# A change to a kernel

A Trainium2 kernel in raw Bass. Each change is traced through the code before it is run; then its result is given, and at the end why.

## The inputs

The reference program's inputs, by name, type and shape:

~~~text
L0_attn_x: float32 [4, 2048, 256]
L0_attn_Wq_down: float32 [256, 1024]
L0_attn_Wk_down: float32 [256, 1024]
L0_attn_Wv_down: float32 [256, 1024]
L0_attn_Wq_up_c: float32 [64, 8]
L0_attn_Wq_up_e: float32 [64, 8]
L0_attn_Wk_up_c: float32 [64, 8]
L0_attn_Wk_up_e: float32 [64, 8]
L0_attn_Wv_up: float32 [64, 16]
L0_attn_Wc: float32 [256, 256]
L0_ffn_Wr: float32 [256, 8]
L0_ffn_br: float32 [8]
L0_ffn_W1: float32 [8, 256, 512]
L0_ffn_b1: float32 [8, 512]
L0_ffn_W2: float32 [8, 512, 256]
L0_ffn_b2: float32 [8, 256]
~~~

## The kernel

This version passes the check below. Parts that the changes do not touch are left out, as marked.

~~~python
from contextlib import ExitStack
import math
import concourse.bass as bass
from concourse import mybir
P = 128
B, T, C = 4, 2048, 256
H, L, DH = 16, 64, 16
DHE = DH // 2
E, F = 8, 512
EPS = 1e-5
TB = 512
TILES = TB // P
CH = T // TB
NB = B * CH
QT = T // P
CC = C // P
HP = H // 2
GH = 4
HG = H // GH
# ... lines 20 to 23 left out
TOP = 2
# ... lines 25 to 29 left out
AX = mybir.AxisListType
# ... lines 31 to 33 left out
I32 = mybir.dt.int32
RSQRT_MAGIC = float(0x5F3759DF)
class Steps:
    def __init__(self, engine, sem, base=0):
        self.engine, self.sem, self.base, self.n = engine, sem, base, 0
    def done(self, instruction):
        instruction.then_inc(self.sem, 1)
        self.n += 1
        self.engine.wait_ge(self.sem, self.base + self.n)
def row_stats(nc, steps, x, stats, mv):
    for j in range(TILES):
        last = nc.vector.bn_stats(stats[:, j, :], x[:, j, :])
    steps.done(last)
    for j in range(TILES):
        last = nc.vector.bn_aggr(mv[:, j, :], stats[:, j, :])
# ... lines 49 to 57 left out
        steps.done(nc.vector.scalar_tensor_tensor(out=tmp[:, :], in0=tmp[:, :], scalar=-0.5, in1=var[:, :],
                                                  op0=ALU.mult, op1=ALU.mult))
        steps.done(nc.vector.scalar_tensor_tensor(out=rstd, in0=tmp[:, :], scalar=1.5, in1=rstd,
                                                  op0=ALU.add, op1=ALU.mult))
# ... lines 62 to 77 left out
        def sb(name, shape, dt):
            return ctx.enter_context(nc.sbuf_tensor(name, shape, dt))
        def sem(name):
            return ctx.enter_context(nc.semaphore(name))
        def bank(name):
            return ctx.enter_context(nc.psum_tensor(name, [P, 512], F32))
        ident = sb("ident1", [P, P], F32)
# ... lines 85 to 93 left out
        xn = sb("xn", [P, 2, TILES, C], F32)
# ... lines 95 to 97 left out
        rstd = sb("rstd", [P, 2, 2 * TILES], F32)
        shift = sb("shift", [P, 2, 2 * TILES], F32)
# ... lines 100 to 122 left out
        scale_made = sem("scale_made1")
        dve_step = sem("dve_step1")
        xn_made = sem("xn_made1")
# ... lines 126 to 143 left out
        block = ctx.enter_context(nc.Block())
# ... lines 145 to 218 left out
            def normalise(n):
                act.wait_ge(scale_made, n // 2 + 1)
                if n >= 2:
                    act.wait_ge(xt_turned, CC * (n - 1) + PRIMED)
                for j in range(TILES):
                    at = n % 2 * TILES + j
                    last = nc.scalar.activation(xn[:, n % 2, j, :], xin[:, n % XAHEAD, j, :], ACT.Identity,
                                                scale=rstd[:, n // 2 % 2, at:at + 1],
                                                bias=shift[:, n // 2 % 2, at:at + 1])
                last.then_inc(xn_made, 1)
# ... lines 229 to 383 left out
STACK = 3 * DH
ROWS = STACK + PARTS
HALF_ROWS = 64
EARLY = 12
# ... lines 388 to 396 left out
STEP_LOW = [max(0, kt - c * TILES) * P for _, c, kt in STEP_LIST]
# ... lines 398 to 402 left out
    groups, at = [], 0
# ... lines 404 to 413 left out
    for i, (w, late) in enumerate(turns):
        tiles = range(EARLY, QT) if late else range(EARLY)
# ... lines 416 to 422 left out
    plan, mode, issued, tile_free = [], "rows", 0.0, [0.0, 0.0]
    vector = scalar = pool = 0.0
    taken, exp_end = [0.0] * SLOTS, [0.0] * 2
    outs, exp_done, masked, rows = [], [], {}, {}
# ... lines 427 to 460 left out
            drained = issued if m == mode == "rows" else max(tile_free)
# ... lines 462 to 510 left out
def attend(nc, parts_dram, v_dram, w1, w2, minus_dram, y_dram, split_dram):
# ... lines 512 to 522 left out
    with ExitStack() as ctx:
        def sb(name, shape, dt):
            return ctx.enter_context(nc.sbuf_tensor(name, shape, dt))
        def sem(name):
            return ctx.enter_context(nc.semaphore(name))
# ... lines 528 to 534 left out
        ident = sb("ident2", [P, P], F32)
# ... lines 536 to 545 left out
        ps_m = [ctx.enter_context(nc.psum_tensor(f"ps_m{i}", [P, 2, 512], F32)) for i in range(SLOTS)]
# ... lines 547 to 576 left out
        block = ctx.enter_context(nc.Block())
# ... lines 578 to 636 left out
        def _(pool):
# ... lines 638 to 663 left out
            for s, (w, c, kt) in enumerate(STEP_LIST):
# ... lines 665 to 667 left out
                for pair in range(2):
# ... lines 669 to 671 left out
                    nc.gpsimd.affine_select(out=tile, in_=tile, compare_op=ALU.is_ge, fill=0.0, base=0,
                                            pattern=[[0, 2], [1, P]], channel_multiplier=-1).then_inc(masked, 1)
# ... lines 674 to 677 left out
        def _(act):
# ... lines 679 to 681 left out
            for par in range(2):
                rows = slice(par * HALF_ROWS + STACK, par * HALF_ROWS + ROWS)
                act.dma_start(k_st[rows, :, :, :].bitcast(F32).rearrange("p u a n -> p (u a) n"),
                              ones[:, :].unsqueeze(1).broadcast_to([PARTS, BUFS * 2, T])).then_inc(ones_placed, 16)
# ... lines 686 to 710 left out
        def _(dve):
# ... lines 712 to 727 left out
            for e, ring in plan_with_ring():
# ... lines 729 to 732 left out
                elif e[0] == "chain":
                    lo, n = (EARLY, QT - EARLY) if e[2] else (0, EARLY)
# ... lines 735 to 738 left out
                elif e[0] == "turn_max":
# ... lines 740 to 747 left out
                    nc.vector.tensor_tensor(out=minus_rows[0:n, 1, :], in0=bank[0:n, 0, 0:P],
                                            in1=minus_rows[0:n, 0, :].bitcast(F32),
                                            op=ALU.subtract).then_inc(piece_taken, 1)
                elif e[0] == "turn_out":
                    c, made = e[1] % 2, e[1] // 2
                    src = ps_m[slot][:, 0, :].rearrange("p (j h d) -> p j h d", j=TILES, h=GH)
                    dve.wait_ge(piece_made, ring + 1)
                    nc.vector.reciprocal(rec[:, c, :, :], src[:, :, :, DH]).then_inc(rec_made, 1)
# ... lines 756 to 758 left out
                    nc.vector.tensor_tensor(out=y_sb[:, c, :, :, :], in0=src[:, :, :, 0:DH],
                                            in1=rec[:, c, :, :].unsqueeze(3).broadcast_to([P, TILES, GH, DH]),
                                            op=ALU.mult).then_inc(piece_taken, 1)
        @block.tensor
        def _(pe):
# ... lines 764 to 769 left out
            for e, ring in plan_with_ring():
                slot = ring % SLOTS
                if e[0] == "scores":
# ... lines 773 to 782 left out
                    for i, (s, h) in enumerate(GROUPS[k]):
                        w, c, kt = STEP_LIST[s]
                        lo = STEP_LOW[s]
# ... lines 786 to 790 left out
                elif e[0] == "sum":
# ... lines 792 to 794 left out
                    lo = STEP_LOW[s]
# ... lines 796 to 808 left out
                else:
# ... lines 810 to 827 left out
                    elif e[0] == "turn_max":
                        n = GH * (QT - EARLY if e[2] else EARLY)
                        pe.wait_ge(minus_made, turn_number(e[1], e[2]) + 1)
                        mm = nc.tensor.transpose(ps_m[slot][0:n, 0, 0:P], minus[:, 0:n], ident[:, :])
                    else:
                        pe.wait_ge(out_copied, e[1] + 1)
                        for j in range(TILES):
                            mm = nc.tensor.transpose(ps_m[slot][:, 0, j * P:(j + 1) * P],
# ... lines 836 to 852 stand in the diff
        def sem(name):
            return ctx.enter_context(nc.semaphore(name))
        def bank(name):
            return ctx.enter_context(nc.psum_tensor(name, [P, 512], F32))
        ident = sb("ident3", [P, P])
# ... lines 858 to 865 left out
        x1 = sb("x1", [P, 2, TILES, C])
        xn = sb("xn3", [P, 2, TILES, C])
# ... lines 868 to 872 left out
        shift = sb("shift3", [P, 2, TILES])
        var = sb("var3", [P, TILES])
        rstd = sb("rstd3", [P, 2, TILES])
# ... lines 876 to 878 left out
        ones_b = sb("ones_b", [P, P], BF16)
        above_b = sb("above_b", [P, P], BF16)
        pattern = sb("pattern", [P, P, WORDS], I32)
# ... lines 882 to 888 left out
        hot = sb("hot", [P, 2, TILES, TOP, E], BF16)
        away = sb("away", [P, TILES])
# ... lines 891 to 896 stand in the diff
        ps_x = [bank(f"ps_x{i}") for i in range(2)]
        ps_r = bank("ps_r")
        ps_l = bank("ps_l")
        ps_c = bank("ps_c")
        ident_made = sem("ident_made3")
        weights_in = sem("weights_in3")
# ... lines 903 to 908 stand in the diff
        turned_copied = sem("turned_copied")
        mixed = sem("mixed")
# ... lines 911 to 914 left out
        scale_made = sem("scale_made")
        xn_made = sem("xn_made3")
# ... lines 917 to 920 left out
        hot_made = sem("hot_made")
        counted = sem("counted")
        counts_read = sem("counts_read")
# ... lines 924 to 928 left out
        pattern_made = sem("pattern_made")
        prefilled = sem("prefilled")
# ... lines 931 to 936 stand in the diff
            if of_x:
# ... lines 938 to 940 left out
            return before + (2 if 1 <= steps <= NB else 0)
        @block.sync
        def _(sp):
# ... lines 944 to 947 left out
            def load_chunks(k):
# ... lines 949 to 954 stand in the diff
            load_y(1)
# ... lines 956 to 961 left out
            for n in range(NB):
                if n + YB < NB:
# ... lines 964 to 979 stand in the diff
        def _(pool):
            make_identity(nc, pool, ident, ident_made)
            nc.gpsimd.memset(ones_f[:, :], 1.0).then_inc(masks_made, 1)
            nc.gpsimd.memset(ones_b[:, :], 1.0).then_inc(masks_made, 1)
            pool.wait_ge(masks_made, 2)
            for out, src in ((above_f, ones_f), (above_b, ones_b)):
                nc.gpsimd.affine_select(out=out[:, :], in_=src[:, :], compare_op=ALU.is_ge, fill=0.0, base=-1,
                                        pattern=[[1, P]], channel_multiplier=-1).then_inc(masks_made, 1)
            def scatter(n):
                pool.wait_ge(entries_made, n + 1)
                pool.wait_ge(slots_made, n + 1)
                for i in range(TOP):
                    for j in range(n * TILES, (n + 1) * TILES):
# ... lines 993 to 999 stand in the diff
        @block.scalar
        def _(act):
            act.dma_start(numbers[:, :], tile_numbers).then_inc(numbers_in, 16)
            at = 0
            def copy_turned(to):
                nonlocal at
                for a in range(CC):
                    act.wait_ge(rows_turned, at + 1)
                    nc.scalar.copy(to[:, a, :], ps_t[at % 3][:, :]).then_inc(turned_copied, 1)
                    at += 1
            def normalise(n):
# ... lines 1011 to 1030 stand in the diff
                if n == 0:
                    act.wait_ge(mixed, 2)
                    copy_turned(yt)
                if 1 <= n <= NB:
                    normalise(n - 1)
# ... lines 1036 to 1043 left out
                if 1 <= n <= NB:
                    act.wait_ge(routed, n)
                    if n > 1:
# ... lines 1047 to 1053 stand in the diff
            reduce = nc.vector.tensor_reduce
            by_token = [P, TILES, E]
            setup = Steps(dve, set_step)
            dve.wait_ge(numbers_in, 16)
            setup.done(ts(pattern[:, :, 0], numbers[:, 0:P], 1.0, float(B * T), ALU.mult, ALU.add))
            setup.done(nc.vector.memset(pattern[:, :, 1:WORDS].bitcast(F32), 0.0))
# ... lines 1060 to 1068 stand in the diff
                last = ts(lane[:, j:j + 1], ps_c[:, 0:1], float(TILES), float(j), ALU.mult, ALU.add)
            setup.done(last)
            for j in range(TILES):
                last = ts(ids[:, :].rearrange("p (n j) -> p n j", j=TILES)[:, :, j], numbers[:, 0:NB], float(TB),
                          lane[:, j:j + 1], ALU.mult, ALU.add)
# ... lines 1074 to 1082 left out
            def next_gate(instruction):
                instruction.then_inc(gate_step, 1)
                gate.n += 1
            def after_norm():
                dve.wait_ge(norm_step, norm.n)
            def after_gate():
                dve.wait_ge(gate_step, gate.n)
# ... lines 1090 to 1112 left out
            def gate_hot(m, i):
                after_gate()
                return tt(out=hot[:, m % 2, :, i, :], in0=score[:, :, :],
                          in1=top[:, :].unsqueeze(2).broadcast_to(by_token), op=ALU.is_equal)
            for n in range(NB + 2):
                normal, m = n < NB, n - 2
                logits = ps_l[:, 0:TILES * E].rearrange("p (j e) -> p j e", e=E)
# ... lines 1120 to 1126 stand in the diff
                        tt(out=x1[:, n % 2, 2 * i:2 * i + 2, :],
                           in0=ps_x[i][:, :].rearrange("p (j d) -> p j d", j=2),
                           in1=x_in[n % XB][:, 2 * i:2 * i + 2, :], op=ALU.add).then_inc(x1_made, 1)
# ... lines 1130 to 1144 left out
                if normal:
                    after_norm()
                    if n >= 2:
                        dve.wait_ge(xn_made, n - 1)
# ... lines 1149 to 1182 left out
                if m >= 0:
                    tt(out=away[:, :], in0=best[1][:, :], in1=best[0][:, :], op=ALU.subtract).then_inc(away_made, 1)
                    gate_rank()
                if normal:
                    newton_scale()
                if m >= 0:
                    gate_top()
# ... lines 1190 to 1199 stand in the diff
                    newton_scale()
                if m >= 0:
                    after_gate()
                    next_gate(nc.vector.reciprocal(share[:, :], whole[:, :]))
                if normal:
                    newton_update(n % 2)
                if m >= 0:
                    after_gate()
                    tokens = slice(m * TILES, (m + 1) * TILES)
                    nc.vector.tensor_copy(entry[:, tokens, 0, 1].bitcast(F32), share[:, :])
                    tt(out=entry[:, tokens, 1, 1].bitcast(F32), in0=ratio[:, :], in1=share[:, :],
                       op=ALU.mult).then_inc(entries_made, 1)
                if normal:
# ... lines 1213 to 1235 stand in the diff
                    nc.vector.tensor_copy(slots[:, m * TILES:(m + 1) * TILES, :], slot[:, :, :]
                                          ).then_inc(slots_made, 1)
                    dve.wait_ge(counts_read, m + 1)
        @block.tensor
        def _(pe):
# ... lines 1241 to 1275 left out
            def turn_logits(n):
# ... lines 1277 to 1279 left out
                for j in range(TILES):
                    last = nc.tensor.transpose(ps_l[:, j * E:(j + 1) * E], by_expert[:, j * P:(j + 1) * P],
                                               ident[0:E, 0:E])
                last.then_inc(logits_turned, 1)
            def count(n):
                pe.wait_ge(hot_made, n + 1)
# ... lines 1286 to 1298 stand in the diff
            nc.tensor.matmul(ps_c[:, 0:1], above_f[:, :], ones_f[:, 0:1], start=True, stop=True
                             ).then_inc(lanes_counted, 1)
# ... lines 1301 to 1304 left out
            for n in range(NB + 2):
                if n + 1 < NB:
                    mix_heads(n + 1)
                if 1 <= n <= NB:
                    pe.wait_ge(xn_made, n)
# ... lines 1310 to 1313 left out
                    turn_y(n + 2)
                if 1 <= n <= NB:
# ... lines 1316 to 1374 stand in the diff
        def sb(name, shape, dt=F32):
            return ctx.enter_context(nc.sbuf_tensor(name, shape, dt))
        def sem(name):
            return ctx.enter_context(nc.semaphore(name))
        def banks(name):
            return [ctx.enter_context(nc.psum_tensor(f"{name}{i}", [P, 512], F32)) for i in range(2)]
# ... lines 1381 to 1400 stand in the diff
        table_step = sem("table_step")
# ... lines 1402 to 1410 stand in the diff
        h_summed = sem("h_summed")
        h_made = sem("h_made")
        h_turned = sem("h_turned")
        h_hi_made = sem("h_hi_made")
        h_lo_made = sem("h_lo_made")
        y_summed = sem("y_summed")
# ... lines 1417 to 1423 stand in the diff
                if s >= LISTS:
# ... lines 1425 to 1432 stand in the diff
            sp.wait_ge(listed_rows, 16 * NT * TOP)
            for s in range(LISTS):
                load(s)
            for s in range(LISTS, TILE_COUNT):
# ... lines 1437 to 1525 stand in the diff
                dve.wait_ge(x_hi_made, s + 1)
                nc.vector.tensor_tensor(out=x_lo[:, s % 2, :], in0=ps_x[s % 2][:, 0:C],
                                        in1=x_hi[:, s % 2, :].bitcast(F32), op=ALU.subtract).then_inc(x_lo_made, 1)
            def add_bias(s, e):
                dve.wait_ge(h_summed, s + 1)
                nc.vector.tensor_tensor(out=h[:, s % 2, :], in0=ps_h[s % 2][:, :],
                                        in1=b1_sb[:, bass.ds(e, 1), :].rearrange("p a n -> p (a n)"),
                                        op=ALU.add).then_inc(h_made, 1)
            def low_hidden(s):
                dve.wait_ge(h_hi_made, s + 1)
                nc.vector.scalar_tensor_tensor(out=h_lo[:, s % 2, :], in0=ps_t[s % 2][:, :], scalar=0.0,
                                               in1=h_hi[:, s % 2, :].bitcast(F32), op0=ALU.max,
                                               op1=ALU.subtract).then_inc(h_lo_made, 1)
            def add_second_bias(s, e):
                dve.wait_ge(y_summed, s + 1)
                if s >= YBUFS:
                    dve.wait_ge(z_made, s - YBUFS + 1)
# ... lines 1543 to 1558 stand in the diff
            es = experts_at(dve, expert_of, 0)
            low_rows(0)
            dve.wait_ge(biases_in, 32)
# ... lines 1562 to 1567 left out
            for s in range(TILE_COUNT):
                if s % 2 == 0:
                    es = experts_at(dve, expert_of, s)
                if s + 2 < TILE_COUNT:
                    add_bias(s + 2, es[s % 2 + 2])
# ... lines 1573 to 1595 stand in the diff
                if s >= 2:
                    pe.wait_ge(h_made, s - 1)
                for a in range(CC):
                    chunk = bass.ds(e * CC + a, 1)
# ... lines 1600 to 1612 left out
            def second_layer(s, e):
                pe.wait_ge(h_lo_made, s + 1)
                if s >= 2:
                    pe.wait_ge(y_made, s - 1)
                for f in range(FO):
                    chunk = bass.ds(e * 2 + HALF + f // 2, 1)
                    cols, to = slice(f * P, (f + 1) * P), slice((f % 2) * C, (f % 2 + 1) * C)
# ... lines 1620 to 1623 left out
            pe.wait_ge(slots_made, NB)
# ... lines 1625 to 1645 left out
def experts_at(eng, expert_of, s):
    if s + 3 < E:
        return [s, s + 1, s + 2, s + 3]
    word = eng.value_load(expert_of[0:1, s:s + 1], min_val=0, max_val=E ** 4 - 1)
    return [word % E, word // E % E, word // (E * E) % E, word // (E * E * E)]
def transformer_block(nc, w, out):
    parts_dram = nc.dram_tensor("parts_dram", (2, PARTS, 2, DHE, H, B * T), F32).ap()
# ... lines 1653 to 1655 left out
    y_dram = nc.dram_tensor("y_dram", (B * T, C), F32).ap()
    split_dram = [nc.dram_tensor(f"split_{half}", (P, CHUNKS, WCH), F32).ap() for half in ("hi", "lo")]
    project(nc, w["L0_attn_x"], (w["L0_attn_Wq_down"], w["L0_attn_Wk_down"], w["L0_attn_Wv_down"]),
            ((w["L0_attn_Wq_up_c"], w["L0_attn_Wq_up_e"]), (w["L0_attn_Wk_up_c"], w["L0_attn_Wk_up_e"]),
# ... lines 1660 to 1666 stand in the diff
        biases = [ctx.enter_context(nc.sbuf_tensor(name, [P, E, width], F32))
                  for name, width in (("b1_sb", F), ("b2_sb", C))]
        biases_in = ctx.enter_context(nc.semaphore("biases_in"))
        slots_made = ctx.enter_context(nc.semaphore("slots_made"))
# ... lines 1671 to 1683 stand in the diff
def kernel(**inputs):
    import numpy as np
# ... lines 1686 to 1694 left out
    arrays["tile_numbers"] = np.tile(np.arange(SLOT_TILES, dtype=np.float32), (P, 1))
# ... lines 1696 to 1701 left out
~~~

## The check

Each version is built for the chip and then run in the instruction-level simulator with its race detector on. The run must end, and the outputs must be finite and agree with the reference within bounds. A version can fail by a data race, a semaphore race, a deadlock, NaN or inf, wrong values, a read of memory that it has not written, or a refusal by the build. The simulator fills memory that was never written with NaN and refuses most reads of bytes that still belong to an earlier tile. The race detector takes semaphore waits and drains, with what follows from them, as order. Queue order serves between TensorE's matmuls and transposes, except in the row-tile case below; on another engine it does not order a compute instruction's write after an earlier compute instruction's read, whatever the distance. It also counts as data races, when nothing orders them, two engines on one PSUM bank and 32-partition quadrant, reads included; two matmuls from different row tiles of one tiling mode into one bank and quadrant; and two Pool instructions in which different Q7 cores both read or both write the same 16 partitions, the cores being counted from each operand's start partition. A wait on an engine's compute instruction covers its earlier compute instructions. Most reads of SBUF or PSUM bytes last written under another tensor's name are refused, padding included.

## Change 1, to the kernel above

~~~diff
--- before.py
+++ after.py
@@ -836,17 +836,16 @@
                                                      out_sb[:, e[1] % CH, j * P:(j + 1) * P], ident[:, :])
                     mm.then_inc(piece_made, 1)
 SLOT_TILES = TOP * B * T // P + E
-PASS_TILES = (B * T + E * (P - 1)) // P
-TILE_COUNT = TOP * PASS_TILES
+TILE_COUNT = (TOP * B * T + E * (P - 1)) // P
 REGION = B * T
-LIST_ROWS = TOP * E * REGION + E * P
-WORDS = 4
+LIST_ROWS = E * REGION + E * P
+WORDS = 2
 NT = B * T // P
 WLOADS = 4
 YB = 4
 XB = 4
 def mix(nc, x, y_dram, wc, wr, br, split_dram, tile_numbers, w_sb, b1, b2, biases, biases_in, block, slots_made, scattered, numbers, run, entry, slots, rows_dram,
-        pairs_dram, list_dram):
+        list_dram, out):
     with ExitStack() as ctx:
         def sb(name, shape, dt=F32):
             return ctx.enter_context(nc.sbuf_tensor(name, shape, dt))
@@ -891,6 +890,8 @@
         ratio = sb("ratio", [P, TILES])
         share = sb("share", [P, TILES])
         whole = sb("whole", [P, TILES])
+        both = sb("both", [P, 2, TILES, E], BF16)
+        spot = sb("spot", [P, TILES, E])
         place = sb("place", [P, TILES, TOP, E])
         slot = sb("slot", [P, TILES, TOP])
         ps_t = [bank(f"ps_turn{i}") for i in range(3)]
@@ -903,6 +904,7 @@
         numbers_in = sem("numbers_in")
         y_loaded = [sem(f"y_loaded{u}") for u in range(YB)]
         x_loaded = [sem(f"x_loaded{u}") for u in range(XB)]
+        x1_stored = [sem(f"x1_stored{u}") for u in range(2)]
         rows_stored = [sem(f"rows_stored{u}") for u in range(2)]
         experts_in = sem("experts_in")
         rows_turned = sem("rows_turned")
@@ -931,6 +933,7 @@
         x_v = x.rearrange("b (c p j) d -> (b c) p j d", p=P, j=TILES)
         y_v = y_dram.rearrange("(n p j) d -> n p j d", p=P, j=TILES)
         rows_v = rows_dram[0:B * T, :].rearrange("(n p j) d -> n p j d", p=P, j=TILES)
+        out_v = out.rearrange("b (c p j) d -> (b c) p j d", p=P, j=TILES)
         def units(n, of_x):
             steps = n + 1 if of_x else n - 2
             before = 2 * 2 + sum((2 if 1 <= m <= NB else 0) + (2 if m + 2 < NB else 0) for m in range(max(steps, 0)))
@@ -949,6 +952,9 @@
                 chunks = slice(k // 2 * WLOADS, (k // 2 + 1) * WLOADS)
                 sp.dma_start(w_sb[k % 2][:, chunks, :].bitcast(F32), split_dram[k % 2][:, chunks, :]
                              ).then_inc(experts_in, 16)
+            def store_rows(n):
+                sp.wait_ge(xn_made, n + 1)
+                sp.dma_start(rows_v[n, :, :, :], xn[:, n % 2, :, :]).then_inc(rows_stored[n % 2], 16)
             load_y(0)
             sp.dma_start(wc_sb[:, :, :], wc.rearrange("(a p) n -> p a n", p=P)).then_inc(weights_in, 16)
             load_x(0)
@@ -964,16 +970,20 @@
                     sp.wait_ge(rows_turned, units(n, False) + 2)
                     load_y(n + YB)
                 sp.wait_ge(x1_made, 2 * n + 2)
-                sp.dma_start(rows_v[n, :, :, :], x1[:, n % 2, :, :]).then_inc(rows_stored[n % 2], 16)
+                sp.dma_start(out_v[n, :, :, :], x1[:, n % 2, :, :]).then_inc(x1_stored[n % 2], 16)
+                if n >= 1:
+                    store_rows(n - 1)
                 if n + XB < NB:
                     load_x(n + XB)
                 load_chunks(n)
+            store_rows(NB - 1)
             sp.wait_ge(rows_turned, units(NB - 1, False) + 2)
             for bias, to, width in ((b1, b1_sb, F), (b2, b2_sb, C)):
                 sp.dma_start(to[:, :, :].rearrange("p e n -> p (e n)"),
                              bias.rearrange("(a e) n -> a (e n)", a=1).broadcast_to([P, E * width])
                              ).then_inc(biases_in, 16)
             for u in range(2):
+                sp.wait_ge(x1_stored[u], 16 * (NB // 2))
                 sp.wait_ge(rows_stored[u], 16 * (NB // 2))
             sp.wait_ge(experts_in, 16 * NB)
         @block.gpsimd
@@ -993,7 +1003,7 @@
                         pool.indirect_dma_start(
                             list_dram[:, :], bass.IndirectOffsetOnAxis(ap=slots[:, j, i:i + 1], axis=0),
                             entry[:, j, i, :], None).then_inc(scattered, 16)
-            pool.wait_ge(prefilled, 4 * 16)
+            pool.wait_ge(prefilled, 3 * 16)
             for n in range(NB + 2):
                 if n >= 2:
                     scatter(n - 2)
@@ -1011,20 +1021,20 @@
                 act.wait_ge(scale_made, n + 1)
                 if n >= 2:
                     act.wait_ge(rows_turned, units(n - 2, True) + 2)
+                    act.wait_ge(rows_stored[n % 2], 16 * (n // 2))
                 for j in range(TILES):
                     last = nc.scalar.activation(xn[:, n % 2, j, :], x1[:, n % 2, j, :], ACT.Identity,
                                                 scale=rstd[:, n % 2, j:j + 1], bias=shift[:, n % 2, j:j + 1])
                 last.then_inc(xn_made, 1)
             act.wait_ge(pattern_made, 1)
-            act.dma_start(list_dram[0:P * P * 8, :].rearrange("(p g r) w -> p g (r w)", g=8, r=P),
-                          pattern[:, :, :].rearrange("p r w -> p (r w)").unsqueeze(1).broadcast_to([P, 8, P * WORDS])
-                          ).then_inc(prefilled, 16)
-            left = (LIST_ROWS - P * P * 8) // P
-            act.dma_start(list_dram[P * P * 8:LIST_ROWS, :].rearrange("(g r) w -> g (r w)", r=P),
-                          pattern[0:left, :, :].rearrange("p r w -> p (r w)")).then_inc(prefilled, 16)
-            spare = pattern[:, :, :].bitcast(F32).rearrange("p r w -> p (r w)")
-            act.dma_start(rows_dram[B * T:B * T + P, :], spare[:, 0:C]).then_inc(prefilled, 16)
-            act.dma_start(pairs_dram[B * T:B * T + P, :], spare).then_inc(prefilled, 16)
+            whole_fill = E * REGION // (P * P)
+            act.dma_start(list_dram[0:E * REGION, :].rearrange("(p g r) w -> p g (r w)", g=whole_fill, r=P),
+                          pattern[:, :, :].rearrange("p r w -> p (r w)").unsqueeze(1).broadcast_to(
+                              [P, whole_fill, P * WORDS])).then_inc(prefilled, 16)
+            act.dma_start(list_dram[E * REGION:LIST_ROWS, :].rearrange("(g r) w -> g (r w)", r=P),
+                          pattern[0:E, :, :].rearrange("p r w -> p (r w)")).then_inc(prefilled, 16)
+            act.dma_start(rows_dram[B * T:B * T + P, :],
+                          pattern[:, :, :].bitcast(F32).rearrange("p r w -> p (r w)")).then_inc(prefilled, 16)
             copy_turned(yt)
             act.wait_ge(weights_in, 3 * 16)
             for n in range(NB + 2):
@@ -1047,7 +1057,7 @@
                         act.wait_ge(logits_turned, n - 1)
                     nc.scalar.activation(by_expert[:, :], ps_r[0:E, :], ACT.Identity,
                                          bias=br_sb[:, 0:1]).then_inc(by_expert_made, 1)
-            act.wait_ge(prefilled, 4 * 16)
+            act.wait_ge(prefilled, 3 * 16)
         @block.vector
         def _(dve):
             tt, ts, stt = nc.vector.tensor_tensor, nc.vector.tensor_scalar, nc.vector.scalar_tensor_tensor
@@ -1060,9 +1070,8 @@
             dve.sem_inc(pattern_made, 1)
             for e in range(E):
                 last = nc.vector.memset(rank[:, e:e + 1], float(E - e))
-            for i in range(TOP):
-                for e in range(E):
-                    last = nc.vector.memset(run[:, 0, i, e:e + 1], float((i * E + e) * REGION))
+            for e in range(E):
+                last = nc.vector.memset(run[:, 0, e:e + 1], float(e * REGION))
             setup.done(last)
             dve.wait_ge(lanes_counted, 1)
             for j in range(TILES):
@@ -1120,7 +1129,7 @@
                 if normal:
                     dve.wait_ge(x_loaded[n % XB], 16 * (n // XB + 1))
                     if n >= 2:
-                        dve.wait_ge(rows_stored[n % 2], 16 * (n // 2))
+                        dve.wait_ge(x1_stored[n % 2], 16 * (n // 2))
                         dve.wait_ge(xn_made, n - 1)
                     for i in range(2):
                         dve.wait_ge(mixed, 2 * n + i + 1)
@@ -1190,10 +1199,13 @@
                 if normal:
                     newton_update(n % 2)
                 if m >= 0:
-                    gate_hot(m, 1).then_inc(hot_made, 1)
+                    next_gate(gate_hot(m, 1))
                 if normal:
                     newton_square(n % 2)
                 if m >= 0:
+                    after_gate()
+                    tt(out=both[:, m % 2, :, :], in0=hot[:, m % 2, :, 0, :], in1=hot[:, m % 2, :, 1, :],
+                       op=ALU.add).then_inc(hot_made, 1)
                     dve.wait_ge(ratio_made, m + 1)
                     next_gate(ts(whole[:, :], ratio[:, :], 1.0, None, ALU.add))
                 if normal:
@@ -1213,23 +1225,16 @@
                     after_norm()
                     stt(out=shift[:, n % 2, :], in0=mv[:, :, 0], scalar=-1.0, in1=rstd[:, n % 2, :],
                         op0=ALU.mult, op1=ALU.mult).then_inc(scale_made, 1)
-                if normal:
-                    dve.wait_ge(scale_made, n + 1)
-                    here = slice(n * TILES, (n + 1) * TILES)
-                    for word, values in ((2, rstd), (3, shift)):
-                        nc.vector.tensor_copy(entry[:, here, :, word].bitcast(F32),
-                                              values[:, n % 2, :].unsqueeze(2).broadcast_to([P, TILES, TOP]))
                 if m >= 0:
-                    dve.wait_ge(hot_made, m + 1)
                     dve.wait_ge(counted, m + 1)
-                    next_gate(tt(out=place[:, :, :, :], in0=ps_c[:, 0:TILES * TOP * E].rearrange(
-                        "p (j i e) -> p j i e", i=TOP, e=E),
-                        in1=run[:, m % 2, :, :].unsqueeze(1).broadcast_to([P, TILES, TOP, E]), op=ALU.add))
-                    tt(out=run[:, 1 - m % 2, :, :], in0=ps_c[:, TILES * TOP * E:(TILES + 1) * TOP * E].rearrange(
-                        "p (i e) -> p i e", e=E), in1=run[:, m % 2, :, :], op=ALU.add).then_inc(counts_read, 1)
+                    next_gate(tt(out=spot[:, :, :], in0=ps_c[:, 0:TILES * E].rearrange("p (j e) -> p j e", e=E),
+                                 in1=run[:, m % 2, :].unsqueeze(1).broadcast_to(by_token), op=ALU.add))
+                    tt(out=run[:, 1 - m % 2, :], in0=ps_c[:, TILES * E:(TILES + 1) * E], in1=run[:, m % 2, :],
+                       op=ALU.add).then_inc(counts_read, 1)
                     after_gate()
-                    next_gate(tt(out=place[:, :, :, :], in0=place[:, :, :, :], in1=hot[:, m % 2, :, :, :],
-                                 op=ALU.mult))
+                    next_gate(tt(out=place[:, :, :, :],
+                                 in0=spot[:, :, :].unsqueeze(2).broadcast_to([P, TILES, TOP, E]),
+                                 in1=hot[:, m % 2, :, :, :], op=ALU.mult))
                     after_gate()
                     next_gate(reduce(slot[:, :, :], place[:, :, :, :], AX.X, ALU.add))
                     after_gate()
@@ -1286,13 +1291,13 @@
                 if n >= 1:
                     pe.wait_ge(counts_read, n)
                     pe.wait_ge(slots_made, n)
-                here = hot[:, n % 2, :, :, :].rearrange("p j i e -> p j (i e)")
+                here = both[:, n % 2, :, :]
                 for j in range(TILES):
-                    nc.tensor.matmul(ps_c[:, j * TOP * E:(j + 1) * TOP * E], above_b[:, :], here[:, j, :],
+                    nc.tensor.matmul(ps_c[:, j * E:(j + 1) * E], above_b[:, :], here[:, j, :],
                                      start=(j == 0), stop=False, skip_group_check=True)
                 for j in range(TILES):
                     for to in range(j + 1, TILES + 1):
-                        last = nc.tensor.matmul(ps_c[:, to * TOP * E:(to + 1) * TOP * E], ones_b[:, :], here[:, j, :],
+                        last = nc.tensor.matmul(ps_c[:, to * E:(to + 1) * E], ones_b[:, :], here[:, j, :],
                                                 start=False, stop=True, skip_group_check=True)
                 last.then_inc(counted, 1)
             pe.wait_ge(masks_made, 4)
@@ -1316,59 +1321,46 @@
                     route(n - 1)
                     turn_logits(n - 1)
 def tiles_by_expert(nc, dve, step, numbers, counts, row_of, expert_of, space):
-    own, whole_i, tiles, ends, passed, expert, skipped, beyond, clipped, word = space
+    own, whole_i, tiles, ends, passed, expert, skipped, clipped, word = space
     tt, ts, stt = nc.vector.tensor_tensor, nc.vector.tensor_scalar, nc.vector.scalar_tensor_tensor
     steps = Steps(dve, step)
     nc.vector.memset(clipped[:, TILE_COUNT:TILE_COUNT + 3], 0.0)
-    for i in range(TOP):
-        at = i * PASS_TILES
-        nc.vector.tensor_copy(clipped[:, at:at + E], numbers[:, 0:E])
-        for e in range(E):
-            last = ts(own[:, i, e:e + 1], counts[:, i, e:e + 1], float(-(i * E + e) * REGION - 1), 0.0, ALU.add,
-                      ALU.max)
+    nc.vector.tensor_copy(clipped[:, 0:E], numbers[:, 0:E])
+    for e in range(E):
+        last = ts(own[:, e:e + 1], counts[:, e:e + 1], float(-e * REGION - 1), 0.0, ALU.add, ALU.max)
     steps.done(last)
-    steps.done(nc.vector.tensor_copy(whole_i[:, :, :], own[:, :, :]))
-    steps.done(ts(whole_i[:, :, :], whole_i[:, :, :], P.bit_length() - 1, None, ALU.logical_shift_right))
-    steps.done(nc.vector.tensor_copy(tiles[:, :, :], whole_i[:, :, :]))
+    steps.done(nc.vector.tensor_copy(whole_i[:, :], own[:, :]))
+    steps.done(ts(whole_i[:, :], whole_i[:, :], P.bit_length() - 1, None, ALU.logical_shift_right))
+    steps.done(nc.vector.tensor_copy(tiles[:, :], whole_i[:, :]))
     end, at, d = tiles, 0, 1
     while d < E:
         new = ends[at]
-        nc.vector.tensor_copy(new[:, :, 0:d], end[:, :, 0:d])
-        steps.done(tt(out=new[:, :, d:E], in0=end[:, :, d:E], in1=end[:, :, 0:E - d], op=ALU.add))
+        nc.vector.tensor_copy(new[:, 0:d], end[:, 0:d])
+        steps.done(tt(out=new[:, d:E], in0=end[:, d:E], in1=end[:, 0:E - d], op=ALU.add))
         end, at, d = new, 1 - at, 2 * d
     table = [P, MORE, E]
     number = numbers[:, 0:MORE]
-    for i in range(TOP):
-        here = slice(i * PASS_TILES + E, (i + 1) * PASS_TILES)
-        steps.done(tt(out=passed[:, :, :], in0=number.unsqueeze(2).broadcast_to(table),
-                      in1=end[:, i, :].unsqueeze(1).broadcast_to(table), op=ALU.is_ge))
-        steps.done(nc.vector.tensor_reduce(expert[:, :], passed[:, :, :], AX.X, ALU.add))
-        steps.done(tt(out=passed[:, :, :], in0=passed[:, :, :],
-                      in1=tiles[:, i, :].unsqueeze(1).broadcast_to(table), op=ALU.mult))
-        steps.done(nc.vector.tensor_reduce(skipped[:, :], passed[:, :, :], AX.X, ALU.add))
-        ts(clipped[:, here], expert[:, :], float(E - 1), None, ALU.min)
-        ts(beyond[:, :], expert[:, :], float(E), float((TOP - 1 - i) * E * REGION), ALU.is_ge, ALU.mult)
-        steps.done(tt(out=skipped[:, :], in0=number, in1=skipped[:, :], op=ALU.subtract))
-        steps.done(stt(out=skipped[:, :], in0=skipped[:, :], scalar=float(P), in1=beyond[:, :],
-                       op0=ALU.mult, op1=ALU.add))
-        steps.done(stt(out=skipped[:, :], in0=expert[:, :], scalar=float(REGION), in1=skipped[:, :],
-                       op0=ALU.mult, op1=ALU.add))
-        steps.done(ts(row_of[:, here], skipped[:, :], float(i * E * REGION + P), None, ALU.add))
+    here = slice(E, TILE_COUNT)
+    steps.done(tt(out=passed[:, :, :], in0=number.unsqueeze(2).broadcast_to(table),
+                  in1=end[:, :].unsqueeze(1).broadcast_to(table), op=ALU.is_ge))
+    steps.done(nc.vector.tensor_reduce(expert[:, :], passed[:, :, :], AX.X, ALU.add))
+    steps.done(tt(out=passed[:, :, :], in0=passed[:, :, :],
+                  in1=tiles[:, :].unsqueeze(1).broadcast_to(table), op=ALU.mult))
+    steps.done(nc.vector.tensor_reduce(skipped[:, :], passed[:, :, :], AX.X, ALU.add))
+    ts(clipped[:, here], expert[:, :], float(E - 1), None, ALU.min)
+    steps.done(tt(out=skipped[:, :], in0=number, in1=skipped[:, :], op=ALU.subtract))
+    steps.done(ts(skipped[:, :], skipped[:, :], float(P), float(P), ALU.mult, ALU.add))
+    steps.done(stt(out=row_of[:, here], in0=expert[:, :], scalar=float(REGION), in1=skipped[:, :],
+                   op0=ALU.mult, op1=ALU.add))
     nxt = [clipped[:, i:i + TILE_COUNT] for i in range(4)]
     steps.done(stt(out=word[:, :], in0=nxt[3], scalar=float(E), in1=nxt[2], op0=ALU.mult, op1=ALU.add))
     steps.done(stt(out=word[:, :], in0=word[:, :], scalar=float(E), in1=nxt[1], op0=ALU.mult, op1=ALU.add))
     steps.done(stt(out=expert_of[:, :], in0=word[:, :], scalar=float(E), in1=nxt[0], op0=ALU.mult, op1=ALU.add))
 LISTS = 14
 ROWBUFS = 12
-XBUFS = 2
-YBUFS = 4
-LAG = 2
-EARLY_ROWS = ROWBUFS - 1
-MORE = PASS_TILES - E
-def rows_landed(s):
-    early = range(PASS_TILES, PASS_TILES + EARLY_ROWS)
-    return 16 * (s // ROWBUFS + 1 + len([t for t in early if t < s and t % ROWBUFS == s % ROWBUFS]))
-def experts(nc, block, slots_made, listed_rows, w_sb, numbers, counts, entry, slots, biases, biases_in, rows_dram, pairs_dram, list_dram, out):
+YBUFS = 2
+MORE = TILE_COUNT - E
+def experts(nc, block, slots_made, listed_rows, w_sb, numbers, counts, entry, slots, biases, biases_in, rows_dram, list_dram, out):
     w_hi, w_lo = w_sb
     FO = F // P
     with ExitStack() as ctx:
@@ -1381,20 +1373,18 @@
         b1_sb, b2_sb = biases
         ident = sb("ident5", [P, P])
         lists = sb("lists", [P, LISTS, WORDS], I32)
-        rows = sb("rows", [P, ROWBUFS, 2 * C])
+        rows = sb("rows", [P, ROWBUFS, C])
         x_hi = sb("x_hi", [P, 2, C], F32R)
         x_lo = sb("x_lo", [P, 2, C], F32R)
         h = sb("h", [P, 2, F])
         h_hi = sb("h_hi", [P, 2, F], F32R)
         h_lo = sb("h_lo", [P, 2, F], F32R)
         y = sb("y", [P, YBUFS, C])
-        xn = sb("xn5", [P, XBUFS, C])
-        late = sb("late", [P, EARLY_ROWS], I32)
         row_of = sb("row_of", [P, TILE_COUNT], I32)
         expert_of = sb("expert_of", [P, TILE_COUNT], I32)
-        space = (sb("own", [P, TOP, E]), sb("whole_i", [P, TOP, E], I32), sb("tiles", [P, TOP, E]),
-                 [sb(f"ends{i}", [P, TOP, E]) for i in range(2)], sb("passed", [P, MORE, E]),
-                 sb("expert", [P, MORE]), sb("skipped", [P, MORE]), sb("beyond", [P, MORE]),
+        space = (sb("own", [P, E]), sb("whole_i", [P, E], I32), sb("tiles", [P, E]),
+                 [sb(f"ends{i}", [P, E]) for i in range(2)], sb("passed", [P, MORE, E]),
+                 sb("expert", [P, MORE]), sb("skipped", [P, MORE]),
                  sb("clipped", [P, TILE_COUNT + 3]), sb("word", [P, TILE_COUNT]))
         ps_x, ps_h, ps_t, ps_y = (banks(name) for name in ("ps_rows", "ps_hidden", "ps_turned", "ps_out"))
         ident_made = sem("ident_made5")
@@ -1402,9 +1392,7 @@
         table_made = sem("table_made")
         list_in = [sem(f"list_in{u}") for u in range(LISTS // 2)]
         gathered = [sem(f"gathered{u}") for u in range(ROWBUFS)]
-        late_index = sem("late_index")
         scattered = [sem(f"scattered{u}") for u in range(ROWBUFS)]
-        xn_made = sem("xn_made5")
         x_turned = sem("x_turned")
         x_hi_made = sem("x_hi_made")
         x_lo_made = sem("x_lo_made")
@@ -1417,7 +1405,6 @@
         y_made = sem("y_made")
         z_made = sem("z_made")
         out_v = out.rearrange("b t c -> (b t) c")
-        halves_v = pairs_dram.rearrange("r (h d) -> (r h) d", h=2)
         @block.sync
         def _(sp):
             def load(s):
@@ -1425,8 +1412,7 @@
                     sp.wait_ge(scattered[(s - LISTS) % ROWBUFS], 16 * ((s - LISTS) // ROWBUFS + 1))
                 if s == E:
                     sp.wait_ge(table_made, 1)
-                i, t = s // PASS_TILES, s % PASS_TILES
-                row = ((i * E + t) * REGION if t < E else
+                row = (s * REGION if s < E else
                        sp.value_load(row_of[0:1, s:s + 1], min_val=0, max_val=LIST_ROWS - P))
                 sp.dma_start(lists[:, s % LISTS, :], list_dram[bass.ds(row, P), :]).then_inc(list_in[s % LISTS // 2], 16)
             sp.wait_ge(slots_made, NB)
@@ -1437,89 +1423,55 @@
                 load(s)
         @block.gpsimd
         def _(pool):
-            def free(s):
+            def gather(s):
+                pool.wait_ge(list_in[s % LISTS // 2], 32 * (s // LISTS + 1))
                 if s >= ROWBUFS:
                     pool.wait_ge(scattered[s % ROWBUFS], 16 * (s // ROWBUFS))
-            def gather(s):
-                pool.wait_ge(list_in[s % LISTS // 2], 32 * (s // LISTS + 1))
-                free(s)
-                src, width = (rows_dram, C) if s < PASS_TILES else (pairs_dram, 2 * C)
-                pool.indirect_dma_start(rows[:, s % ROWBUFS, 0:width], None, src[:, :],
+                pool.indirect_dma_start(rows[:, s % ROWBUFS, :], None, rows_dram[:, :],
                                         bass.IndirectOffsetOnAxis(ap=lists[:, s % LISTS, 0:1], axis=0)
                                         ).then_inc(gathered[s % ROWBUFS], 16)
-            def gather_first_half(s):
-                k = s - PASS_TILES
-                pool.wait_ge(list_in[s % LISTS // 2], 32 * (s // LISTS + 1))
-                free(s)
-                pool.indirect_dma_start(rows[:, s % ROWBUFS, 0:C], None, rows_dram[:, :],
-                                        bass.IndirectOffsetOnAxis(ap=lists[:, s % LISTS, 0:1], axis=0)
-                                        ).then_inc(gathered[s % ROWBUFS], 16)
-                nc.gpsimd.tensor_scalar(late[:, k:k + 1], lists[:, s % LISTS, 0:1], 2.0, 1.0, ALU.mult, ALU.add
-                                        ).then_inc(late_index, 1)
-            def gather_second_half(s):
-                k = s - PASS_TILES
-                pool.wait_ge(late_index, k + 1)
-                pool.wait_ge(gathered[s % ROWBUFS], rows_landed(s))
-                pool.indirect_dma_start(rows[:, s % ROWBUFS, C:2 * C], None, halves_v[:, :],
-                                        bass.IndirectOffsetOnAxis(ap=late[:, k:k + 1], axis=0)
-                                        ).then_inc(gathered[s % ROWBUFS], 16)
-            def scatter(s):
+            def add_to_out(s):
+                if s:
+                    pool.wait_ge(scattered[(s - 1) % ROWBUFS], 16 * ((s - 1) // ROWBUFS + 1))
                 pool.wait_ge(z_made, s + 1)
-                to, lo = (pairs_dram, 0) if s < PASS_TILES else (out_v, C)
-                pool.indirect_dma_start(to[:, :], bass.IndirectOffsetOnAxis(ap=lists[:, s % LISTS, 0:1], axis=0),
-                                        rows[:, s % ROWBUFS, lo:2 * C], None, bounds_check=B * T - 1,
-                                        oob_is_err=False).then_inc(scattered[s % ROWBUFS], 16)
+                pool.indirect_dma_start(out_v[:, :], bass.IndirectOffsetOnAxis(ap=lists[:, s % LISTS, 0:1], axis=0),
+                                        rows[:, s % ROWBUFS, :], None, bounds_check=B * T - 1, oob_is_err=False,
+                                        compute_op=ALU.add).then_inc(scattered[s % ROWBUFS], 16)
             pool.wait_ge(slots_made, NB)
             make_identity(nc, pool, ident, ident_made)
             for s in range(ROWBUFS - 1):
                 gather(s)
             for s in range(TILE_COUNT):
-                scatter(s)
-                ahead = s + ROWBUFS - 1
-                if ahead < PASS_TILES or PASS_TILES + EARLY_ROWS <= ahead < TILE_COUNT:
-                    gather(ahead)
-                elif ahead < TILE_COUNT:
-                    gather_first_half(ahead)
-                if s == PASS_TILES - 1:
-                    for u in range(ROWBUFS):
-                        pool.wait_ge(scattered[u], 16 * len(range(u, PASS_TILES, ROWBUFS)))
-                    for ahead in range(PASS_TILES, PASS_TILES + EARLY_ROWS):
-                        gather_second_half(ahead)
+                add_to_out(s)
+                if s + ROWBUFS - 1 < TILE_COUNT:
+                    gather(s + ROWBUFS - 1)
             for u in range(ROWBUFS):
                 pool.wait_ge(scattered[u], 16 * len(range(u, TILE_COUNT, ROWBUFS)))
         @block.scalar
         def _(act):
-            def normalise(s):
-                act.wait_ge(list_in[s % LISTS // 2], 32 * (s // LISTS + 1))
-                act.wait_ge(gathered[s % ROWBUFS], rows_landed(s))
-                if s >= XBUFS:
-                    act.wait_ge(x_turned, s - XBUFS + 1)
-                nc.scalar.activation(xn[:, s % XBUFS, :], rows[:, s % ROWBUFS, 0:C], ACT.Identity,
-                                     scale=lists[:, s % LISTS, 2:3].bitcast(F32),
-                                     bias=lists[:, s % LISTS, 3:4].bitcast(F32)).then_inc(xn_made, 1)
             def high_rows(s):
                 act.wait_ge(x_turned, s + 1)
                 nc.scalar.copy(x_hi[:, s % 2, :], ps_x[s % 2][:, 0:C]).then_inc(x_hi_made, 1)
             def high_hidden(s):
                 act.wait_ge(h_turned, s + 1)
                 nc.scalar.activation(h_hi[:, s % 2, :], ps_t[s % 2][:, :], ACT.Relu).then_inc(h_hi_made, 1)
+            def share_out(s):
+                act.wait_ge(list_in[s % LISTS // 2], 32 * (s // LISTS + 1))
+                act.wait_ge(y_made, s + 1)
+                nc.scalar.activation(rows[:, s % ROWBUFS, :], y[:, s % YBUFS, :], ACT.Identity,
+                                     scale=lists[:, s % LISTS, 1:2].bitcast(F32)).then_inc(z_made, 1)
             act.wait_ge(slots_made, NB)
-            normalise(0)
-            normalise(1)
             high_rows(0)
-            normalise(2)
             high_rows(1)
-            normalise(3)
             high_hidden(0)
             high_rows(2)
             high_hidden(1)
             for s in range(TILE_COUNT):
-                if s + 4 < TILE_COUNT:
-                    normalise(s + 4)
                 if s + 3 < TILE_COUNT:
                     high_rows(s + 3)
                 if s + 2 < TILE_COUNT:
                     high_hidden(s + 2)
+                share_out(s)
         @block.vector
         def _(dve):
             def low_rows(s):
@@ -1543,16 +1495,6 @@
                 nc.vector.tensor_tensor(out=y[:, s % YBUFS, :], in0=ps_y[s % 2][:, 0:C],
                                         in1=b2_sb[:, bass.ds(e, 1), :].rearrange("p a n -> p (a n)"),
                                         op=ALU.add).then_inc(y_made, 1)
-            def add_rows(s):
-                late_half = 16 if PASS_TILES <= s < PASS_TILES + EARLY_ROWS else 0
-                dve.wait_ge(gathered[s % ROWBUFS], rows_landed(s) + late_half)
-                dve.wait_ge(list_in[s % LISTS // 2], 32 * (s // LISTS + 1))
-                dve.wait_ge(y_made, s + 1)
-                lo = 0 if s < PASS_TILES else C
-                nc.vector.scalar_tensor_tensor(out=rows[:, s % ROWBUFS, C:2 * C], in0=y[:, s % YBUFS, :],
-                                               scalar=lists[:, s % LISTS, 1:2].bitcast(F32),
-                                               in1=rows[:, s % ROWBUFS, lo:lo + C], op0=ALU.mult, op1=ALU.add
-                                               ).then_inc(z_made, 1)
             dve.wait_ge(slots_made, NB)
             tiles_by_expert(nc, dve, table_step, numbers, counts, row_of, expert_of, space)
             dve.sem_inc(table_made, 1)
@@ -1573,23 +1515,17 @@
                 if s + 3 < TILE_COUNT:
                     low_rows(s + 3)
                 add_second_bias(s, es[s % 2])
-                if s < PASS_TILES:
-                    add_rows(s)
-                elif s >= PASS_TILES + LAG:
-                    add_rows(s - LAG)
                 if s + 2 < TILE_COUNT:
                     low_hidden(s + 2)
-            for s in range(TILE_COUNT - LAG, TILE_COUNT):
-                add_rows(s)
         @block.tensor
         def _(pe):
             def turn_rows(s):
-                pe.wait_ge(xn_made, s + 1)
+                pe.wait_ge(gathered[s % ROWBUFS], 16 * (s // ROWBUFS + 1))
                 if s >= 2:
                     pe.wait_ge(x_lo_made, s - 1)
                 for a in range(CC):
                     last = nc.tensor.transpose(ps_x[s % 2][:, a * P:(a + 1) * P],
-                                               xn[:, s % XBUFS, a * P:(a + 1) * P], ident[:, :])
+                                               rows[:, s % ROWBUFS, a * P:(a + 1) * P], ident[:, :])
                 last.then_inc(x_turned, 1)
             def first_layer(s, e):
                 pe.wait_ge(x_lo_made, s + 1)
@@ -1660,7 +1596,6 @@
              (w["L0_attn_Wv_up"],)), w["rope_cos"], w["rope_sin"], parts_dram, v_dram)
     attend(nc, parts_dram, v_dram, w["L0_ffn_W1"], w["L0_ffn_W2"], minus_dram, y_dram, split_dram)
     rows_dram = nc.dram_tensor("rows_dram", (B * T + P, C), F32).ap()
-    pairs_dram = nc.dram_tensor("pairs_dram", (B * T + P, 2 * C), F32).ap()
     list_dram = nc.dram_tensor("list_dram", (LIST_ROWS, WORDS), I32).ap()
     with ExitStack() as ctx:
         w_sb = [ctx.enter_context(nc.sbuf_tensor(f"experts_{half}", [P, CHUNKS, WCH], F32R)) for half in ("hi", "lo")]
@@ -1671,13 +1606,13 @@
         scattered = ctx.enter_context(nc.semaphore("scattered"))
         block = ctx.enter_context(nc.Block())
         numbers = ctx.enter_context(nc.sbuf_tensor("numbers", [P, SLOT_TILES], F32))
-        run = ctx.enter_context(nc.sbuf_tensor("run", [P, 2, TOP, E], F32))
+        run = ctx.enter_context(nc.sbuf_tensor("run", [P, 2, E], F32))
         entry = ctx.enter_context(nc.sbuf_tensor("entry", [P, NT, TOP, WORDS], I32))
         slots = ctx.enter_context(nc.sbuf_tensor("slots", [P, NT, TOP], I32))
         mix(nc, w["L0_attn_x"], y_dram, w["L0_attn_Wc"], w["L0_ffn_Wr"], w["L0_ffn_br"], split_dram,
-            w["tile_numbers"], w_sb, w["L0_ffn_b1"], w["L0_ffn_b2"], biases, biases_in, block, slots_made, scattered, numbers, run, entry, slots, rows_dram, pairs_dram, list_dram)
-        experts(nc, block, slots_made, scattered, w_sb, numbers, run[:, NB % 2, :, :], entry, slots, biases, biases_in, rows_dram, pairs_dram,
-                list_dram, out)
+            w["tile_numbers"], w_sb, w["L0_ffn_b1"], w["L0_ffn_b2"], biases, biases_in, block, slots_made, scattered, numbers, run, entry, slots, rows_dram, list_dram, out)
+        experts(nc, block, slots_made, scattered, w_sb, numbers, run[:, NB % 2, :], entry, slots, biases, biases_in,
+                rows_dram, list_dram, out)
 _INS = ["L0_attn_x", "L0_attn_Wq_down", "L0_attn_Wk_down", "L0_attn_Wv_down", "L0_attn_Wq_up_c",
         "L0_attn_Wq_up_e", "L0_attn_Wk_up_c", "L0_attn_Wk_up_e", "L0_attn_Wv_up", "L0_attn_Wc",
         "L0_ffn_Wr", "L0_ffn_br", "L0_ffn_W1", "L0_ffn_b1", "L0_ffn_W2", "L0_ffn_b2"]
~~~

### Trace

1. Hunks in order.
- Constants: `TILE_COUNT` becomes one formula, `LIST_ROWS` is halved and `WORDS` goes from 4 to 2.
- mix buffers: `both` and `spot` are added, and `run` drops its pass axis.
- mix sync: x1 goes to `out` under `x1_stored`. `store_rows` writes xn to `rows_dram` under `rows_stored`.
- mix Pool and scalar: `prefilled` falls from 64 to 48, and `normalise` gains a `rows_stored` wait.
- mix vector: the run seeds, `both`, `hot_made` and the spot/place chain change. The entry words 2 and 3 and the waits on `scale_made` and `hot_made` go.
- mix tensor: `count` uses 40 columns of `ps_c`.
- Table: `tiles_by_expert` works on one pass.
- experts: `rows` is C wide, `YBUFS` is 2, xn/late/pairs go, the gather is plain, and the output is an accumulating indirect DMA. ACT gets `share_out`; `turn_rows` reads `rows`.

2. Constants by hand. TOP*B*T = 16384 and E*(P-1) = 1016, so 17400 // 128 = 135 and `TILE_COUNT` = 135. The old count was 2 * 71 = 142. `MORE` = 127, within the 136 columns of `numbers`. `LIST_ROWS` = 65536 + 1024 = 66560. The tile count has changed from even to odd, which is kept for step 9.

3. Prefill. `whole_fill` = 65536 // 16384 = 4, so `(p g r) w` has p = 128 and rows of 256 words, matching `pattern`. The tail takes 1024 rows as g = 8, from `pattern[0:E]`. The `rows_dram` tail is [128, 256], and P*WORDS = 256 matches C. Three DMAs give 48, and both waits ask for 3 * 16. Every row of the list is written before the scatters.

4. x1 and xn stores. Does DVE overwrite x1 in flight? At n = 2 it waits `x1_stored[0]` for 16 and `xn_made` for 1, which covers the store of 0 and the ACT read. `normalise(2)` waits `rows_stored[0]` for 16, which `store_rows(0)` gives at sync trip 1. At n = 15, 16 * 7 = 112 matches stores 1, 3, ..., 13. Sync trip n waits `xn_made` for n, which needs scale n-1 and, from n = 3 on, also `rows_turned` and the `rows_stored` of `store_rows(n - 3)`, issued at sync trip n-2, so no cycle shows. At the end each of the four semaphores reaches 16 * 8 and is waited for.

5. Gate chain. `both` reads hot 0 and hot 1 after `after_gate()`, and hot 1 is now a gate step, so the wait covers hot 0 too. `both[m % 2]` is rewritten two trips later, after `dve.wait_ge(counted, m + 1)` of trip m. `spot` is read by the place product, itself a gate step waited for before the reduce. `run[1 - m % 2]` is followed by gate waits and by `dve.wait_ge(counts_read, m + 1)`. In PSUM, the j = 0 matmul starts the bank and later ones find clear bits and overwrite, then add; the Trainium skill's PSUM page gives that rule for disjoint columns. Columns 32 to 39 hold the totals. No fault appears.

6. The removed `dve.wait_ge(scale_made, n + 1)` also ordered the shift op's read of `mv` before its next write. From n = 2 on, the gate steps that follow cover it. For n = 0 and 1 the cover would be the step waits between statistics and aggregation in the next trip; those lines are left out. The bn_aggr must wait for bn_stats output, and such a wait covers the earlier shift. Nothing printed contradicts that.

7. Table. `own` = max(count - 1, 0), shifted by 7, gives the extra tiles per expert. The total is at least 120. The largest number is 126, so a spare row is at most 65536 + 128 * 6 + 128 = 66432, exactly `LIST_ROWS - P`. `clipped` is 138 wide and is filled as 8 + 127 + 3. The word is below 4096. The table holds.

8. Accumulation into `out`. Does an add meet an x1 store or another add? List loads come on sync after the final `x1_stored` waits, and the add depends on them through `list_in`, `gathered`, `y_made` and `z_made`. Each add waits for the previous one's `scattered`. Within one tile a token appears once, as both its slots lie in different expert regions; spare indices from B*T up are dropped by `bounds_check=B * T - 1`. The DMA page of the Trainium skill asks for unique indices and a wait before another access, and both are met. Accumulation is issued from Pool, the engine that page requires.

9. List semaphores with an odd count. `load(s)` adds 16 to `list_in[s % LISTS // 2]`; two neighbouring tiles share one. `gather(s)` waits for `32 * (s // LISTS + 1)`, that is, both tiles of the pair.
- s = 0: semaphore 0, wait 32, given by loads 0 and 1.
- s = 14: semaphore 0, wait 64, given by 0, 1, 14, 15. Load 15 waits only for scatter 1, already reached when gather(14) follows add 3.
- s = 132: 132 % 14 = 6, semaphore 3, wait 320, with 133 present.
- s = 134: 134 = 9 * 14 + 8, semaphore 4, wait 32 * 10 = 320.

10. Does anything supply the 320? The loads with s % 14 of 8 or 9 are 8, 9, 22, 23, ..., 120, 121, which is 18 loads, plus 134: 19 loads, 304. Tile 135 would be the partner, but `for s in range(LISTS, TILE_COUNT)` ends at 134. The loop is followed directly by the Pool block, and `load` is printed whole, so no extra increment is hidden. Under the old count of 142 the last tile was 141, with 141 % 14 = 1, whose partner 140 existed.

11. What stalls. Pool reaches gather(134) after add_to_out(123), since 123 + 11 = 134. `pool.wait_ge(list_in[4], 320)` stops at 304 for ever. Pool then issues no add for 124 and later. PE waits in `turn_rows(134)` for `gathered[2]`, and ACT's `share_out(134)` has the same unreachable wait.

12. Remaining places. `YBUFS` = 2: `add_second_bias(s)` waits `z_made` for s - 1, made by `share_out(s - 2)`, so no cycle. `share_out` overwrites `rows` after `y_made`, downstream of the PE transposes. The `lists` slot is reloaded after the scatter of s - 14, later than ACT's scale read. No race stands out before the stall.

13. Weighing. The routing, table and accumulation look consistent. The one fault found is certain on every schedule: 135 tiles leave the last pair half filled, and the wait for 320 can be met only up to 304. The forecast is that the run never ends, with Pool stuck at gather(134).

Verdict before the run: it deadlocks (chance of passing: 3 in 100).

### Result

The version deadlocked.

~~~text
DeadlockException: Deadlock detected!
simulate(): machine quiescent with 8 timeline(s) still parked — deadlock:
  Core 0: PL is stuck at I-32165 (EventSemaphore, just before kernel.py:1430): list_in4 (Sem214) is 304 and must be >= 320. Everything found on this core that adds to it has run; SP I-30878 (DMACopy, kernel.py:1417) is the last in program order.
  Core 0: DVE is stuck at I-37255 (TensorTensor, kernel.py:1479): x_hi_made (Sem242) is 134 and must be >= 135. ACT I-33167 (TensorCopy, kernel.py:1454) would add 1, but ACT is stuck at it.
  Core 0: ACT is stuck at I-33167 (TensorCopy, kernel.py:1454): x_turned (Sem241) is 134 and must be >= 135. PE I-50167 (Matmult, kernel.py:1527) would add 1, but comes 2 instructions after I-50165, where PE is stuck.
  Core 0: PE is stuck at I-50165 (EventSemaphore, just before kernel.py:1527): gathered2 (Sem219) is 176 and must be >= 192. PL I-32168 (DMACopy, kernel.py:1430) would add 16, but comes 2 instructions after I-32165, where PL is stuck.
  Core 0: SP is stuck at I-50462 (EventSemaphore, just after kernel.py:1417): barrier_Pool_Activation_PE_DVE_SP_release (Sem97) is 0 and must be >= 1. PL I-50465 (EventSemaphore) would add 4, but comes 45 instructions after I-32165, where PL is stuck.
~~~

## Trying a fix

Steps 9 to 11 found this fault. PL stands at `list_in4` with 304 against 320, the wait of `gather(134)`; `gathered2` at 176 against 192 holds PE, whose stop then holds ACT and DVE. A repair must ask only for loads that exist, in `share_out` as well.

~~~diff
--- before.py
+++ after.py
@@ -1361,4 +1361,7 @@
 YBUFS = 2
 MORE = TILE_COUNT - E
+def lists_landed(s):
+    loads = range(min((s // LISTS + 1) * LISTS, TILE_COUNT))
+    return 16 * len([t for t in loads if t % LISTS // 2 == s % LISTS // 2])
 def experts(nc, block, slots_made, listed_rows, w_sb, numbers, counts, entry, slots, biases, biases_in, rows_dram, list_dram, out):
     w_hi, w_lo = w_sb
@@ -1425,5 +1428,5 @@
         def _(pool):
             def gather(s):
-                pool.wait_ge(list_in[s % LISTS // 2], 32 * (s // LISTS + 1))
+                pool.wait_ge(list_in[s % LISTS // 2], lists_landed(s))
                 if s >= ROWBUFS:
                     pool.wait_ge(scattered[s % ROWBUFS], 16 * (s // ROWBUFS))
@@ -1457,5 +1460,5 @@
                 nc.scalar.activation(h_hi[:, s % 2, :], ps_t[s % 2][:, :], ACT.Relu).then_inc(h_hi_made, 1)
             def share_out(s):
-                act.wait_ge(list_in[s % LISTS // 2], 32 * (s // LISTS + 1))
+                act.wait_ge(list_in[s % LISTS // 2], lists_landed(s))
                 act.wait_ge(y_made, s + 1)
                 nc.scalar.activation(rows[:, s % ROWBUFS, :], y[:, s % YBUFS, :], ACT.Identity,
~~~

For tile 134 both waits become 16 * 19 = 304, the full sum of all loads on that semaphore, so its own load is covered. Every other tile keeps its old count; tile 132 still asks for 320. No buffer or instruction is added. The remaining risk is a race or wrong values that the stall hid, in the accumulation or in left-out lines of the tensor block that handle an odd tile count. The printed waits there look complete, so a pass is likely. Chance of passing: 85 in 100.

The patched version passed the check.

The run confirms that waits of 304 for tile 134 end the deadlock, and no further fault was reported; the patched version was not run on a chip. The patch cures the fault: every load is still waited for, and no overlap or part of the change is given up. The cause's "must ask only for loads that exist" is too strong, since one more increment of 16 on that semaphore would also reach 320. The two hunks that alter waits were not tested apart.

## Why change 1 failed

A wait can be met only up to the sum of its increments; the rule follows from the code's arithmetic. Before the change `TILE_COUNT` was even, and `LISTS` is even too, so each tile had its partner and asking for both loads of a pair was always possible. A chip would hang too; the Trainium skill's page on debugging hangs lists an unsatisfiable semaphore wait as a cause (not run).

The trace in hindsight. The forecast was right. Step 10 decided it, by counting the loads against the wait of step 9; step 2 had already marked the change from even to odd. The stuck points of step 11 match the message. Step 1's "halved" is inexact: `LIST_ROWS` falls from 132096 to 66560, because only the region term is halved and `E * P` stays; step 2 has the right value, and nothing rests on the word. Step 6 rested on left-out lines for trips 0 and 1, with an inferred wait between statistics and aggregation. The patched version keeps those lines and the accumulating DMA of step 8, so the checker has no objection to either. That settles nothing about the chip.

To carry over. When a change alters a tile count and neighbouring tiles share a semaphore, add up the increments that the last group really receives and compare them with its wait, above all when the count turns from even to odd.
